# A change to a kernel

A Trainium2 kernel in Tile for eight cores. Each change is traced through the code before it is run; then its result is given, and at the end why.

## The inputs

From the reference program:

~~~python
kernel_name = 'mk_adaln_ffn_d2_seqx_r4_cb9d26'
~~~

The reference program's inputs, by name, type and shape, before any split over the cores:

~~~text
x: bfloat16 [4, 512, 256]
cond_8: bfloat16 [4, 8]
L0_cond_weight: bfloat16 [8, 256, 256]
L0_cond_mask: bfloat16 [256, 256]
L0_cond_bias: bfloat16 [256]
L0_ffn_router_w: bfloat16 [8, 256]
L0_ffn_expert_weights: bfloat16 [8, 256, 256]
L1_cond_W_base: bfloat16 [256, 256]
L1_cond_b_base: bfloat16 [256]
L1_cond_As: bfloat16 [8, 16, 256]
L1_cond_Bs: bfloat16 [8, 256, 16]
L1_ffn_gate_w: bfloat16 [256, 8]
L1_ffn_exp_gate: bfloat16 [8, 256, 352]
L1_ffn_exp_up: bfloat16 [8, 256, 352]
L1_ffn_exp_down: bfloat16 [8, 352, 256]
L1_ffn_sh_gate: bfloat16 [2, 256, 352]
L1_ffn_sh_up: bfloat16 [2, 256, 352]
L1_ffn_sh_down: bfloat16 [2, 352, 256]
~~~

## The kernel

This version passes the check below.

~~~python
from contextlib import ExitStack
from concourse import bass, mybir
from concourse.libnrt import (
    PhysicalAddress,
    get_dma_mask_from_physical,
    logical_to_physical_core_id,
)
BF = mybir.dt.bfloat16
F32 = mybir.dt.float32
ACT = mybir.ActivationFunctionType
OP = mybir.AluOpType
AX = mybir.AxisListType
CORES = [list(range(8))]
T = 256
D = 256
E = 8
F = 352
SENDS = (((0, 128), (128, 128)), ((0, 128), (128, 80), (208, 48)))
FCH = ((0, 128), (128, 128), (256, 96))
SLOTS = 128
REACH = 72
WIDE = (0, 128, F - 128)
def input_shard_spec():
    return {
        "x": (("core_a", "core_b"), "hbm", None),
        "L0_cond_weight": (None, ("core_a", "core_b", "hbm"), None),
        "L0_cond_mask": (("core_a", "core_b", "hbm"), None),
    }
def kernel(tc, ins, outs):
    nc = tc.nc
    out = outs[0]
    out_rows = out[:, :, :].flatten_outer_dims().rearrange("(r c p) d -> p r c d", r=8, p=128)
    PE, DVE, ACTE, SP = (mybir.EngineType.PE, mybir.EngineType.DVE, mybir.EngineType.Activation, mybir.EngineType.SP)
    POOL = mybir.EngineType.Pool
    with (
        tc.sbuf_pool(name="const", bufs=1) as cp,
        tc.sbuf_pool(name="wts", bufs=1) as wp,
        tc.sbuf_pool(name="work", bufs=1) as sb,
        tc.sbuf_pool(name="rot", bufs=6) as rot,
        tc.psum_pool(name="ps", bufs=7) as ps,
        tc.psum_pool(name="ps1", bufs=1) as ps1,
        tc.tile_pool(name="dram", bufs=1, space=bass.MemoryType.DRAM) as dp,
    ):
        with tc.manual_schedule(engines={PE, DVE, ACTE, SP, POOL}):
            fins, gath = _compute(tc, ins, cp, wp, sb, rot, ps, ps1, dp)
        pieces = [(c, d0, dn) for c, sends in enumerate(SENDS) for d0, dn in sends]
        with tc.collective(replica_groups=CORES, shared_outs=[b[:] for b in gath], sems=2 * len(pieces)) as cc:
            for arm in tc.SwitchCoreId([POOL, SP, ACTE], n=256):
                rank = arm.logical % 8
                if rank == 0:
                    cc.wait_entry_barrier(synchronizes=[b[:] for b in gath])
                    for c in range(2):
                        nc.gpsimd.dma_start(out=out_rows[:, 0, c], in_=fins[c][:])
                        for odd in (1, 0):
                            first = 0 if odd else 1
                            for m, (pc, d0, dn) in enumerate(pieces):
                                if pc == c:
                                    cc.wait_inc(
                                        cc.sems[2 * m + odd], (4 if odd else 3) * 8,
                                        acquire=[gath[c][:, first::2, d0 : d0 + dn]],
                                    )
                            (nc.sync if odd else nc.scalar).dma_start(
                                out=out_rows[:, 1 + first :: 2, c], in_=gath[c][:, first::2]
                            )
                    continue
                me = arm.pa.phys
                dst = logical_to_physical_core_id(arm.logical - rank, arm.node_id_4)
                mask_ = get_dma_mask_from_physical(me, dst)
                engines = [e for e in range(16) if mask_ >> e & 1][:8]
                pa = PhysicalAddress.from_phys(dst, node_id=arm.node_id_4)
                for m, (c, d0, dn) in enumerate(pieces):
                    cc.remote_dma(
                        gath[c][:, rank - 1, d0 : d0 + dn],
                        fins[c][:, d0 : d0 + dn],
                        remote_sem=cc.sems[2 * m + rank % 2],
                        pid=pa.pnc,
                        routing_id=pa.rid,
                        dma_engine_mask=sum(1 << e for e in engines),
                    )
def _compute(tc, ins, cp, wp, sb, rot, ps, ps1, dp):
    PE, DVE, ACTE = (mybir.EngineType.PE, mybir.EngineType.DVE, mybir.EngineType.Activation)
    nc = tc.nc
    v, a, t, g = nc.vector, nc.scalar, nc.tensor, nc.gpsimd
    warm = cp.tile([128, D], BF, name="warm")
    v.memset(warm[:], 1.0)
    ones = warm[:, 0:128]
    ident = cp.tile([128, 128], BF, name="ident")
    g.affine_select(
        out=ident[:], in_=ones, pattern=[[-1, 128]], compare_op=OP.is_equal, fill=0.0, base=0, channel_multiplier=1
    )
    rows = cp.tile([128, D], BF, name="rows")
    v.memset(rows[:], 0.0)
    g.dma_start(out=rows[E : E + 1], in_=ins["L0_cond_bias"].rearrange("(a p) -> a p", a=1))
    g.dma_start(out=rows[0:E], in_=ins["L0_ffn_router_w"][:, :])
    wball = [cp.tile([128, 8, 32], BF, name=f"wball{tt}") for tt in range(2)]
    exchange = ExitStack()
    cc = exchange.enter_context(tc.collective(replica_groups=CORES, shared_outs=[b[:] for b in wball], sems=2))
    yall = cp.tile([128, 4, E], BF, name="yall")
    nc.sync.dma_start(out=yall[:], in_=ins["cond_8"][:, :].unsqueeze(0).to_broadcast([128, 4, E]))
    wsl = cp.tile([128, 2, D], BF, name="wsl")
    a.dma_start(out=wsl[:], in_=ins["L0_cond_weight"].rearrange("e (o h) t -> (e o) h t", h=2))
    mask = cp.tile([32, D], BF, name="mask")
    nc.sync.dma_start(out=mask[:], in_=ins["L0_cond_mask"][:, :])
    xn = cp.tile([128, 2, D], BF, name="xn")
    a.dma_start(out=xn[:], in_=ins["x"][0].rearrange("(c p) d -> p c d", p=128))
    Bs = cp.tile([128, 2, E, 16], BF, name="Bs")
    we = wp.tile([128, 2, E, D], BF, name="we")
    def load_expert(h, c):
        nc.sync.dma_start(
            out=we[:, c, 2 * h : 2 * h + 2],
            in_=ins["L0_ffn_expert_weights"][2 * h : 2 * h + 2, c * 128 : c * 128 + 128, :].rearrange("e p o -> p e o"),
        )
    for h, c in ((0, 0), (1, 0), (2, 0)):
        load_expert(h, c)
    wbase = cp.tile([128, 2, D], BF, name="wbase")
    nc.sync.dma_start(out=wbase[:], in_=ins["L1_cond_W_base"].rearrange("(c p) t -> p c t", p=128))
    a.preload_act_table(ACT.Exp)
    idle = ps.tile([128, D], F32, name="big")
    def keep_warm(n):
        for _ in range(n):
            t.matmul(idle[:], lhsT=ones, rhs=warm[:], start=True, stop=True)
    keep_warm(11)
    by_row = ident[:].rearrange("p (e o) -> p o e", e=E)
    rsel = cp.tile([128, 16], F32, name="rsel")
    v.tensor_reduce(out=rsel[:], in_=by_row, axis=AX.X, op=OP.add)
    esel = cp.tile([128, E], F32, name="esel")
    v.tensor_reduce(out=esel[:], in_=ident[:].rearrange("p (e o) -> p e o", e=E), axis=AX.X, op=OP.add)
    ysel = cp.tile([128, 4, E], F32, name="ysel")
    v.tensor_tensor(out=ysel[:], in0=yall[:], in1=esel[:].unsqueeze(1).to_broadcast([128, 4, E]), op=OP.mult)
    ycol = cp.tile([128, 4], F32, name="ycol")
    v.tensor_reduce(out=ycol[:], in_=ysel[:], axis=AX.X, op=OP.add)
    yrep = cp.tile([128, 4, 16], BF, name="yrep")
    v.tensor_tensor(
        out=yrep[:], in0=rsel[:].unsqueeze(1).to_broadcast([128, 4, 16]),
        in1=ycol[:].unsqueeze(2).to_broadcast([128, 4, 16]), op=OP.mult,
    )
    pw = [ps.tile([128, 4, 16, 2], F32, name="big") for tt in range(2)]
    def weighted_rows(tt):
        for h in range(2):
            t.matmul(
                pw[tt][:, :, :, h], lhsT=wsl[:, h, tt * 128 : tt * 128 + 128], rhs=yrep[:], start=True, stop=True
            )
    tpm = ps1.tile([128, 2, 32], BF, name="tp")
    for tt in range(2):
        t.transpose(tpm[:, tt], mask[:, tt * 128 : tt * 128 + 128], ident[0:32, 0:32])
    maskT = cp.tile([128, 2, 32], BF, name="maskT")
    v.tensor_copy(maskT[:], tpm[:])
    weighted_rows(0)
    weighted_rows(1)
    keep_warm(1)
    send = [cp.tile([128, 4, 2, 32], BF, name=f"send{tt}") for tt in range(2)]
    for tt in range(2):
        v.tensor_tensor(
            out=send[tt][:],
            in0=pw[tt][:].rearrange("p b o h -> p b (o h)").unsqueeze(2).to_broadcast([128, 4, 2, 32]),
            in1=maskT[:, tt].unsqueeze(1).unsqueeze(1).to_broadcast([128, 4, 2, 32]),
            op=OP.mult,
        )
    a.copy(we[0:1, 1, 0, 0:1], send[0][0:1, 0, 0, 0:1])
    idx = cp.tile([128, 128, E], BF, name="idx")
    g.tensor_copy(idx[:], ident[:].unsqueeze(2).to_broadcast([128, 128, E]))
    spot = cp.tile([128, 2, 128], BF, name="spot")
    g.memset(spot[:], 0.0)
    sel = cp.tile([128, 2, 2, SLOTS, 4], BF, name="sel")
    ybc = cp.tile([128, E], BF, name="ybc")
    pid = g.partition_id()
    g.dma_start(out=ybc[:], in_=ins["cond_8"][bass.ds(pid // 2, 1), :].to_broadcast([128, E]))
    for tt in range(2):
        inc = cc.remote_dma_broadcast_einops(
            wball[tt][:], send[tt][:].rearrange("p b k f -> p (b k) f"), remote_sem=cc.sems[tt],
            rearrange="R p S f -> S p R f",
        )
    for tt in range(2):
        cc.wait_inc(cc.sems[tt], inc, acquire=[wball[tt][:]])
    exchange.close()
    for h, c in ((0, 1), (1, 1), (2, 1), (3, 0), (3, 1)):
        load_expert(h, c)
    for o in range(2):
        nc.sync.dma_start(out=Bs[:, o], in_=ins["L1_cond_Bs"][:, o * 128 : o * 128 + 128, :].rearrange("e p r -> p e r"))
    As = cp.tile([128, D], BF, name="As")
    nc.sync.dma_start(out=As[:], in_=ins["L1_cond_As"].rearrange("e r c -> (e r) c"))
    sgu = [[wp.tile([128, 2, F], BF, name=f"sgu{k}{i}") for i in range(2)] for k in range(2)]
    rgu = [wp.tile([128, 2, E, F], BF, name=f"rgu{k}") for k in range(2)]
    for i in range(2):
        for k, key in enumerate(("gate", "up")):
            nc.sync.dma_start(out=sgu[k][i][:], in_=ins["L1_ffn_sh_" + key][i].rearrange("(c p) f -> p c f", p=128))
    for e in range(E):
        for k, key in enumerate(("gate", "up")):
            nc.sync.dma_start(
                out=rgu[k][:, :, e], in_=ins["L1_ffn_exp_" + key][e].rearrange("(c p) f -> p c f", p=128)
            )
    sdn = [wp.tile([128, 3, D], BF, name=f"sdn{i}") for i in range(2)]
    rdn = wp.tile([128, E, 3, D], BF, name="rdn")
    spotd = dp.tile([E, T], BF, name="spotd")
    spots = sb.tile([128, E, T], BF, name="spots")
    def load_down(e):
        nc.sync.dma_start(out=rdn[:, e, 0:2], in_=ins["L1_ffn_exp_down"][e, 0:256].rearrange("(c p) d -> p c d", p=128))
        nc.sync.dma_start(out=rdn[32:128, e, 2], in_=ins["L1_ffn_exp_down"][e, 256:F])
    rows1 = cp.tile([128, D], BF, name="rows1")
    v.memset(rows1[:], 0.0)
    g.dma_start(out=rows1[0:1], in_=ins["L1_cond_b_base"].rearrange("(a p) -> a p", a=1))
    gw = cp.tile([128, 2, E], BF, name="gw")
    g.dma_start(out=gw[:], in_=ins["L1_ffn_gate_w"].rearrange("(c p) e -> p c e", p=128))
    rwT = sb.tile([128, 2, E], BF, name="rwT")
    b1T = sb.tile([128, 2, 1], BF, name="b1T")
    xT = sb.tile([128, 2, T], BF, name="xT")
    tpx = ps.tile([128, 2, T], BF, name="big")
    for d in range(2):
        for c in range(2):
            t.transpose(tpx[:, d, c * 128 : c * 128 + 128], xn[:, c, d * 128 : d * 128 + 128], ident[:])
    a.copy(xT[:], tpx[:])
    keep_warm(2)
    px = [ps.tile([128, 2, 128], F32, name="big") for c in range(2)]
    for c in range(2):
        for o in range(2):
            t.matmul(
                px[c][:, o], lhsT=xn[:, c, o * 128 : o * 128 + 128], rhs=ident[:], start=o == 0, stop=False,
                skip_group_check=True,
            )
    ph = [ps.tile([128, T], F32, name="big") for o in range(2)]
    for o in range(2):
        t.matmul(
            ph[o][:], lhsT=rows[:, o * 128 : o * 128 + 128], rhs=ident[:, E : E + 1].to_broadcast([128, T]),
            start=True, stop=False,
        )
    keep_warm(1)
    h0b = sb.tile([128, 2, T], BF, name="h0b")
    h0l = sb.tile([128, 2, T], BF, name="h0l")
    for tt in range(2):
        for o in range(2):
            t.matmul(
                ph[o][:], lhsT=wball[tt][:, 4 * o : 4 * o + 4].rearrange("p r f -> p (r f)"), rhs=xT[:, tt],
                start=False, stop=tt == 1,
            )
    tpr = ps1.tile([128, 2, 128], BF, name="tp")
    for o in range(2):
        t.transpose(tpr[:, o], rows[:, o * 128 : o * 128 + 128], ident[:])
    pwb = ps.tile([128, 2, D], F32, name="big")
    for c in range(2):
        for o in range(2):
            t.matmul(
                pwb[:, c, o * 128 : o * 128 + 128],
                lhsT=wbase[:, o, c * 128 : c * 128 + 128],
                rhs=ident[:],
                start=c == 0 and o == 0,
                stop=False,
                skip_group_check=True,
            )
    for o in range(2):
        a.copy(h0b[:, o], ph[o][:])
    a.copy(rwT[:], tpr[:, :, 0:E])
    for o in (0, 1):
        v.tensor_tensor(out=h0l[:, o], in0=ph[o][:], in1=h0b[:, o], op=OP.subtract)
    G0 = sb.tile([128, E, D], BF, name="G0")
    G1 = sb.tile([128, 4, D], BF, name="G1")
    dg1 = sb.tile([128, 128, 4], BF, name="dg1")
    pend = {}
    def expert_pair(c, e, halves=(0, 1)):
        if 0 in halves:
            pend[c, e] = ps.tile([128, 2, D], F32, name="big")
        pg = pend[c, e]
        for h in halves:
            t.matmul(pg[:], lhsT=h0b[:, h, c * 128 : c * 128 + 128], rhs=we[:, h, e : e + 2], start=h == 0, stop=h == 1)
    def expert_copy(c, e):
        a.copy(G0[:, e : e + 2], pend.pop((c, e))[:])
    m8 = sb.tile([128, 2, 8], F32, name="m80")
    yprod = sb.tile([128, E], F32, name="yprod")
    yown = sb.tile([128, 1], F32, name="yown")
    v.scalar_tensor_tensor(
        out=yprod[:], in0=ybc[:], scalar=1.0, in1=esel[:], op0=OP.mult, op1=OP.mult, accum_out=yown[:, 0:1]
    )
    dl = sb.tile([128, 2, 2, 8], F32, name="dl0")
    ex = sb.tile([128, 2, 2, 8], F32, name="ex0")
    mk0 = sb.tile([128, 2, E], F32, name="mk0")
    em = sb.tile([128, 2, E], F32, name="em0")
    s8 = sb.tile([128, 2, 1], F32, name="s80")
    r8 = sb.tile([128, 2, 1], F32, name="r80")
    s2 = sb.tile([128, 2, 1], F32, name="s20")
    den = sb.tile([128, 2, 1], F32, name="den0")
    rd = sb.tile([128, 2, 1], F32, name="rd0")
    w0 = sb.tile([128, 2, E], BF, name="w0")
    q = sb.tile([128, 2, E], F32, name="q0")
    rb = sb.tile([128, 2], F32, name="rb0")
    dg = sb.tile([128, 128, E], BF, name="dg0")
    dr = sb.tile([128, 2, 128], BF, name="dr0")
    h0s = sb.tile([128, E, 2, 128], BF, name="h0s")
    x1T = sb.tile([128, 2, T], BF, name="x1T")
    h1 = sb.tile([128, 2, T], BF, name="h1")
    chunk = [slice(c * 128, c * 128 + 128) for c in range(2)]
    wide = [128, 2, E]
    Asy = sb.tile([128, D], BF, name="Asy")
    g.tensor_scalar(out=Asy[:], in0=As[:], scalar1=yown[:, 0:1], scalar2=None, op0=OP.mult)
    slot = cp.tile([128, SLOTS, 4], BF, name="slot")
    g.iota(slot[:], pattern=[[1, SLOTS], [0, 4]], base=1, channel_multiplier=0, allow_small_or_imprecise_dtypes=True)
    upto = cp.tile([128, 128], BF, name="upto")
    g.affine_select(
        out=upto[:], in_=ones, pattern=[[1, 128]], compare_op=OP.is_ge, fill=0.0, base=0, channel_multiplier=-1
    )
    minus = cp.tile([128, 128], BF, name="minus")
    g.tensor_scalar(out=minus[:], in0=upto[:], scalar1=-1.0, scalar2=None, op0=OP.mult)
    lift = cp.tile([128, 128], BF, name="lift")
    g.memset(lift[:], 0.0)
    g.memset(lift[0:1], SLOTS + 1.0)
    keep = cp.tile([128, 1], F32, name="keep")
    g.memset(keep[:], 1.0)
    half = cp.tile([128, 1], F32, name="half")
    g.iota(half[:], pattern=[[0, 1]], base=1, channel_multiplier=1, allow_small_or_imprecise_dtypes=True)
    g.tensor_scalar(out=half[:], in0=half[:], scalar1=0.5, scalar2=None, op0=OP.mult)
    g.memset(sel[:, 0, :, REACH:], 0.0)
    g.memset(sel[:, 1, :, 0 : SLOTS - REACH], 0.0)
    gath = [wp.tile([128, 7, D], BF, name=f"gath{c}") for c in range(2)]
    for b in gath:
        g.memset(b[:], 0.0)
    g.memset(rdn[0:32, :, 2], 0.0)
    extra = sb.tile([128, 2, D], F32, name="extra")
    g.memset(extra[:], 0.0)
    expert_pair(0, 0, (0,))
    expert_pair(0, 2, (0,))
    expert_pair(0, 0, (1,))
    plg = ps1.tile([128, 2, E], F32, name="tp")
    for c in range(2):
        for n, (h_, o) in enumerate([(h0b, 0), (h0b, 1), (h0l, 0), (h0l, 1)]):
            t.matmul(plg[:, c], lhsT=h_[:, o, c * 128 : c * 128 + 128], rhs=rwT[:, o, 0:E], start=n == 0, stop=n == 3)
    expert_pair(0, 2, (1,))
    expert_pair(0, 4)
    expert_copy(0, 0)
    for c in range(2):
        v.max(out=m8[:, c], in_=plg[:, c])
    v.tensor_tensor(out=dl[:, :, 0], in0=plg[:], in1=m8[:, :, 0:1].to_broadcast(wide), op=OP.subtract)
    v.tensor_tensor(out=dl[:, :, 1], in0=m8[:], in1=m8[:, :, 0:1].to_broadcast(wide), op=OP.subtract)
    a.copy(G0[:, 2], pend[0, 2][:, 0])
    a.activation(ex[:, :, 0], dl[:, :, 0], ACT.Exp)
    a.activation(ex[:, :, 1], dl[:, :, 1], ACT.Exp)
    v.tensor_tensor(out=mk0[:], in0=plg[:], in1=m8[:, :, 1:2].to_broadcast(wide), op=OP.is_ge)
    a.copy(G0[:, 3], pend.pop((0, 2))[:, 1])
    v.tensor_tensor(out=em[:], in0=ex[:, :, 0], in1=mk0[:], op=OP.mult)
    v.tensor_reduce(out=s8[:], in_=ex[:, :, 0], axis=AX.X, op=OP.add)
    v.tensor_tensor(out=s2[:], in0=ex[:, :, 1, 0:1], in1=ex[:, :, 1, 1:2], op=OP.add)
    v.scalar_tensor_tensor(out=den[:], in0=s8[:], scalar=1e-6, in1=s2[:], op0=OP.mult, op1=OP.add)
    v.reciprocal(rd[:], den[:])
    v.tensor_tensor(out=w0[:], in0=em[:], in1=rd[:].to_broadcast(wide), op=OP.mult)
    for e in (0, 4):
        v.tensor_tensor(
            out=dg[:, :, e : e + 4], in0=idx[:, :, e : e + 4],
            in1=w0[:, 0, e : e + 4].unsqueeze(1).to_broadcast([128, 128, 4]), op=OP.mult,
        )
    v.tensor_tensor(
        out=dg1[:], in0=idx[:, :, 0:4], in1=w0[:, 1, 0:4].unsqueeze(1).to_broadcast([128, 128, 4]), op=OP.mult
    )
    v.reciprocal(r8[:], s8[:])
    for c in range(2):
        v.scalar_tensor_tensor(
            out=q[:, c], in0=w0[:, c], scalar=r8[:, c], in1=ex[:, c, 0], op0=OP.mult, op1=OP.mult,
            accum_out=rb[:, c : c + 1],
        )
    for c in range(2):
        v.tensor_scalar(out=dr[:, c], in0=ident[:], scalar1=rb[:, c : c + 1], scalar2=None, op0=OP.mult)
    expert_copy(0, 4)
    expert_pair(1, 0)
    expert_pair(1, 2)
    expert_pair(0, 6)
    tpb = ps1.tile([128, 4, 128], BF, name="tp")
    for c in range(2):
        t.transpose(tpb[:, c], Bs[:, c].rearrange("p e r -> p (e r)"), ident[:])
    for o in range(2):
        t.transpose(tpb[:, 2 + o], rows1[:, o * 128 : o * 128 + 128], ident[:])
    pb = ps.tile([128, 4, 128], F32, name="big")
    for k in range(4):
        t.matmul(
            pb[:, k], lhsT=w0[:, 1, k + 4 : k + 5].to_broadcast([128, 128]), rhs=ident[:], start=True, stop=True
        )
    a.copy(G1[:, 0:2], pend.pop((1, 0))[:])
    BsT = sb.tile([128, D], BF, name="BsT")
    a.activation(BsT[:], tpb[:, 0:2].rearrange("p c o -> p (c o)"), ACT.Copy, scale=2.0)
    a.copy(b1T[:], tpb[:, 2:4, 0:1])
    expert_copy(0, 6)
    a.copy(G1[:, 2:4], pend.pop((1, 2))[:])
    for k in range(4, E):
        v.tensor_tensor(
            out=h0s[:, k], in0=h0b[:, :, chunk[1]], in1=pb[:, k - 4].unsqueeze(1).to_broadcast([128, 2, 128]), op=OP.mult
        )
    def bias_and_out(c):
        for o in range(2):
            t.matmul(px[c][:, o], lhsT=ones, rhs=dr[:, c], start=False, stop=True, skip_group_check=True)
        a.copy(x1T[:, :, chunk[c]], px[c][:])
    def combine0(es):
        for e in es:
            for o in range(2):
                t.matmul(
                    px[0][:, o], lhsT=G0[:, e, chunk[o]], rhs=dg[:, :, e], start=False, stop=False,
                    skip_group_check=True,
                )
    def combine1(es):
        for e in es:
            for o in range(2):
                t.matmul(
                    px[1][:, o], lhsT=G1[:, e, chunk[o]], rhs=dg1[:, :, e], start=False, stop=False,
                    skip_group_check=True,
                )
    def scaled1(e):
        for o in range(2):
            for h in range(2):
                t.matmul(
                    px[1][:, o], lhsT=we[:, h, e, chunk[o]], rhs=h0s[:, e, h], start=False, stop=False,
                    skip_group_check=True,
                )
    def condition(c):
        p1 = ps.tile([128, 2, 128], F32, name="big")
        for o in range(2):
            for k in range(2):
                t.matmul(p1[:, o], lhsT=w1T[:, k, chunk[o]], rhs=x1T[:, k, chunk[c]], start=k == 0, stop=k == 1)
        v.tensor_tensor(
            out=h1[:, :, chunk[c]], in0=p1[:], in1=b1T[:].to_broadcast([128, 2, 128]), op=OP.add
        )
    combine0(range(6))
    for c in range(2):
        t.matmul(
            pwb[:, c], lhsT=Asy[:, c * 128 : c * 128 + 128], rhs=BsT[:], start=False, stop=True, skip_group_check=True
        )
    w1T = sb.tile([128, 2, D], BF, name="w1T")
    a.copy(w1T[:], pwb[:])
    combine0(range(6, E))
    bias_and_out(0)
    combine1(range(4))
    scaled1(4)
    a.preload_act_table(ACT.Silu)
    condition(0)
    for e in range(5, E):
        scaled1(e)
    bias_and_out(1)
    plg = ps1.tile([128, 4, E], F32, name="tp")
    shared = [[ps.tile([128, 2, T], F32, name="big") for f in range(3)] for i in range(2)]
    def logits(c):
        for o in range(2):
            t.matmul(plg[:, c], lhsT=h1[:, o, chunk[c]], rhs=gw[:, o], start=o == 0, stop=o == 1)
    def shared_gate_up(i, c, chunks=(0, 1, 2)):
        for f in chunks:
            f0, fn = FCH[f]
            for k, w_ in enumerate((sgu[0][i], sgu[1][i])):
                for d in range(2):
                    t.matmul(
                        shared[i][f][0:fn, k, chunk[c]],
                        lhsT=w_[:, d, f0 : f0 + fn],
                        rhs=h1[:, d, chunk[c]],
                        start=d == 0,
                        stop=d == 1,
                    )
    sact = [sb.tile([128, 3, T], BF, name=f"sact{i}") for i in range(2)]
    sgate = [sb.tile([128, 3, T], BF, name=f"sgate{i}") for i in range(2)]
    def silu_shared(i, f, c):
        fn = FCH[f][1]
        a.activation(sgate[i][0:fn, f, chunk[c]], shared[i][f][0:fn, 0, chunk[c]], ACT.Silu)
    def finish_shared(i, f, c, engine=v):
        fn = FCH[f][1]
        engine.tensor_tensor(
            out=sact[i][0:fn, f, chunk[c]], in0=sgate[i][0:fn, f, chunk[c]], in1=shared[i][f][0:fn, 1, chunk[c]],
            op=OP.mult,
        )
    lg1 = sb.tile([128, 2, E], F32, name="lg1")
    m81 = sb.tile([128, 2, 8], F32, name="m81")
    logits(0)
    v.tensor_copy(lg1[:, 0], plg[:, 0])
    v.max(out=m81[:, 0], in_=lg1[:, 0])
    shared_gate_up(0, 0)
    for f in range(3):
        silu_shared(0, f, 0)
    finish_shared(0, 0, 0)
    condition(1)
    finish_shared(0, 1, 0)
    finish_shared(0, 2, 0)
    shared_gate_up(1, 0)
    logits(1)
    for f in range(3):
        silu_shared(1, f, 0)
    h1t = sb.tile([128, 2, D], BF, name="h1t")
    tph = ps.tile([128, 2, D], BF, name="big")
    for c in range(2):
        for d in range(2):
            t.transpose(tph[:, c, chunk[d]], h1[:, d, chunk[c]], ident[:])
    v.tensor_copy(lg1[:, 1], plg[:, 1])
    v.max(out=m81[:, 1], in_=lg1[:, 1])
    mk = sb.tile([128, 2, E], BF, name="mk1")
    v.tensor_tensor(out=mk[:], in0=lg1[:], in1=m81[:, :, 1:2].to_broadcast([128, 2, E]), op=OP.is_ge)
    a.copy(h1t[:], tph[:])
    sm = sb.tile([128, 2, 1], F32, name="sm1")
    v.tensor_tensor(out=sm[:], in0=m81[:, :, 0:1], in1=m81[:, :, 1:2], op=OP.add)
    u1 = sb.tile([128, 2, E], F32, name="u1")
    v.scalar_tensor_tensor(
        out=u1[:], in0=lg1[:], scalar=2.0, in1=sm[:].to_broadcast([128, 2, E]), op0=OP.mult, op1=OP.subtract
    )
    finish_shared(1, 0, 0)
    th = sb.tile([128, 2, E], F32, name="th1")
    a.activation(th[:], u1[:], ACT.Tanh, scale=0.5)
    shared_gate_up(0, 1, (0, 1))
    t.matmul(plg[:, 2], lhsT=upto[:], rhs=mk[:, 0], start=True, stop=True)
    t.matmul(plg[:, 3], lhsT=lift[:], rhs=ones[:, 0:E], start=True, stop=False)
    t.matmul(plg[:, 3], lhsT=minus[:], rhs=mk[:, 1], start=False, stop=True)
    shared_gate_up(0, 1, (2,))
    shared_gate_up(1, 1, (0,))
    v.tensor_tensor(out=spot[:, :, 0:E], in0=plg[:, 2:4], in1=mk[:], op=OP.mult)
    count = sb.tile([128, 3, E], F32, name="count")
    v.tensor_copy(count[:, 0:2], plg[:, 2:4])
    finish_shared(1, 1, 0)
    reach = (slice(0, REACH), slice(SLOTS - REACH, SLOTS))
    def select(c, q_):
        v.tensor_tensor(
            out=sel[:, c, q_, reach[c]], in0=slot[:, reach[c]],
            in1=spot[:, c, 4 * q_ : 4 * q_ + 4].unsqueeze(1).to_broadcast([128, REACH, 4]), op=OP.is_equal,
        )
    xg = [sb.tile([128, 2, 128, 4], BF, name=f"xg{q_}") for q_ in range(2)]
    first = ps.tile([128, 2, T], F32, name="big")
    pxg = [[b[:].rearrange("p k t -> p (k t)") for b in (first, shared[0][0])],
           [b[:].rearrange("p k t -> p (k t)") for b in shared[0][1:]]]
    def gather(q_, ks=range(4)):
        for k in ks:
            c, d = (k % 2, k // 2) if q_ == 0 else (k // 2, k % 2)
            t.matmul(
                pxg[q_][d][:, 4 * reach[c].start : 4 * reach[c].stop], lhsT=h1t[:, c, chunk[d]],
                rhs=sel[:, c, q_, reach[c]].rearrange("p s e -> p (s e)"), start=c == 0, stop=c == 1, skip_group_check=True,
            )
    def gather_copy(q_, d, engine_copy):
        engine_copy(xg[q_][:, d].rearrange("p s e -> p (s e)"), pxg[q_][d])
    select(0, 0)
    w1 = sb.tile([128, 2, E], BF, name="w1")
    v.scalar_tensor_tensor(out=w1[:], in0=th[:], scalar=1.0, in1=mk[:], op0=OP.add, op1=OP.mult)
    g.tensor_tensor(out=count[:, 2], in0=count[:, 0], in1=count[:, 1], op=OP.subtract)
    g.tensor_scalar(out=count[:, 2], in0=count[:, 2], scalar1=SLOTS + 1.0, scalar2=None, op0=OP.add)
    g.tensor_scalar(out=count[:, 0], in0=count[:, 0], scalar1=float(SLOTS - REACH), scalar2=None, op0=OP.add)
    g.tensor_scalar(
        out=count[:, 1], in0=count[:, 1], scalar1=-1.0, scalar2=2.0 * SLOTS + 1 - REACH, op0=OP.mult, op1=OP.add
    )
    pt = ps1.tile([128, T], F32, name="tp")
    for c in range(2):
        t.matmul(pt[:, chunk[c]], lhsT=spot[:, c], rhs=ident[:], start=True, stop=True)
    shared_gate_up(1, 1, (1, 2))
    for f in range(3):
        silu_shared(0, f, 1)
    pts = sb.tile([E, T], BF, name="pts")
    a.activation(pts[:], pt[0:E], ACT.Copy, scale=0.5)
    g.dma_start(out=spotd[:], in_=pts[:])
    select(1, 0)
    finish_shared(0, 0, 1)
    select(0, 1)
    finish_shared(0, 1, 1)
    finish_shared(0, 2, 1)
    select(1, 1)
    for f in range(3):
        silu_shared(1, f, 1)
    gather(0)
    pws = ps1.tile([128, E], F32, name="tp")
    def slot_weights(es):
        for e in es:
            for c in range(2):
                t.matmul(
                    pws[:, e : e + 1], lhsT=sel[:, c, e // 4, :, e % 4], rhs=w1[:, c, e : e + 1], start=c == 0,
                    stop=c == 1,
                )
    gather_copy(0, 0, a.copy)
    gather_copy(0, 1, a.copy)
    finish_shared(1, 2, 0)
    for f in range(3):
        finish_shared(1, f, 1)
    def load_shared_down():
        for i in range(2):
            src = ins["L1_ffn_sh_down"][i]
            nc.sync.dma_start(out=sdn[i][:, 0:2], in_=src[0:256].rearrange("(c p) d -> p c d", p=128))
            nc.sync.dma_start(out=sdn[i][0:96, 2], in_=src[256:F])
    for e in range(E):
        load_down(e)
        if e == 5:
            nc.sync.dma_start(
                out=spots[:].rearrange("p e t -> p (e t)"),
                in_=spotd[:].rearrange("e t -> (e t)").unsqueeze(0).to_broadcast([128, E * T]),
            )
    load_shared_down()
    gather(1, (0,))
    slot_weights((0, 1))
    gather(1, (1,))
    slot_weights((2, 3))
    gather(1, (2, 3))
    slot_weights(range(4, E))
    wslot = sb.tile([128, E], F32, name="wslot")
    v.tensor_scalar(out=wslot[:], in0=pws[:], scalar1=0.5, scalar2=None, op0=OP.mult)
    most = sb.tile([128, 1], mybir.dt.int32, name="most")
    v.tensor_reduce(out=most[:], in_=count[:].rearrange("p k e -> p (k e)"), axis=AX.X, op=OP.max)
    gather_copy(1, 0, a.copy)
    gather_copy(1, 1, a.copy)
    act = [sb.tile([128, 3, 128], BF, name=f"act{e}") for e in range(E)]
    y1 = [sb.tile([128, D], BF, name=f"y1{e}") for e in range(E)]
    place = sb.tile([128, E, T], BF, name="place")
    def routed(e):
        q_, i = divmod(e, 4)
        pgu = [ps.tile([128, 3, 128], F32, name="big") for k in range(2)]
        for k in range(2):
            for d in range(2):
                for f, f0 in enumerate(WIDE):
                    t.matmul(
                        pgu[k][:, f], lhsT=rgu[k][:, d, e, f0 : f0 + 128], rhs=xg[q_][:, d, :, i],
                        start=d == 0 and f == 0, stop=d == 1, skip_group_check=True,
                    )
        s = rot.tile([128, 3, 128], BF, name="s3")
        a.activation(s[:], pgu[0][:], ACT.Silu)
        v.tensor_tensor(out=act[e][:], in0=s[:], in1=pgu[1][:], op=OP.mult)
    def down_routed(e):
        py = ps.tile([128, D], F32, name="big")
        for f in range(3):
            t.matmul(py[:], lhsT=act[e][:, f], rhs=rdn[:, e, f], start=f == 0, stop=f == 2)
        a.activation(y1[e][:], py[:], ACT.Copy, scale=wslot[:, e : e + 1])
    def place_tokens(es):
        v.tensor_scalar(out=place[:, es], in0=spots[:, es], scalar1=half[:, 0:1], scalar2=None, op0=OP.is_equal)
    steps = [(sact[i][0:fn, f], sdn[i][0:fn, f]) for i in range(2) for f, (_, fn) in enumerate(FCH)]
    fins = [sb.tile([128, D], BF, name=f"fin{c}") for c in range(2)]
    def start_part(c, d0, dn):
        acc = ps.tile([128, dn], F32, name="big")
        for d in range(2):
            lo, hi = max(d0, d * 128), min(d0 + dn, d * 128 + 128)
            if lo < hi:
                t.matmul(
                    acc[:, lo - d0 : hi - d0], lhsT=x1T[:, d, chunk[c]], rhs=ident[:, lo - d * 128 : hi - d * 128],
                    start=lo == d0, stop=False, skip_group_check=True,
                )
        return acc, c, d0, dn
    def down_shared(acc, c, d0, dn):
        for lhs, rhs in steps:
            t.matmul(
                acc[:], lhsT=lhs[:, chunk[c]], rhs=rhs[:, d0 : d0 + dn], start=False, stop=False, skip_group_check=True
            )
    def scatter(acc, c, d0, dn, es=range(E)):
        for e in es:
            t.matmul(
                acc[:], lhsT=place[:, e, chunk[c]], rhs=y1[e][:, d0 : d0 + dn], start=False, stop=e == E - 1,
                skip_group_check=True,
            )
    def anew():
        sel2 = sb.tile([128, SLOTS, 4], BF, name="sel2")
        xg2 = sb.tile([128, 2, SLOTS, 4], BF, name="xg2")
        silu2 = sb.tile([128, 3, SLOTS], BF, name="silu2")
        wslot2 = sb.tile([128, 2, E], F32, name="wslot2")
        act2 = [sb.tile([128, 3, SLOTS], BF, name=f"act2{k}") for k in range(2)]
        y2 = [sb.tile([128, 2, 128], BF, name=f"y2{k}") for k in range(2)]
        total = ps1.tile([128, 2, D], F32, name="tp")
        bank = [ps.tile([128, 512], F32, name="big") for k in range(2)]
        v.memset(keep[:], 0.0)
        for c in range(2):
            for d in range(2):
                t.matmul(
                    total[:, c, chunk[d]], lhsT=x1T[:, d, chunk[c]], rhs=ident[:], start=c == 0 and d == 0, stop=False,
                    skip_group_check=True,
                )
            for lhs, rhs in steps:
                t.matmul(total[:, c], lhsT=lhs[:, chunk[c]], rhs=rhs, start=False, stop=False, skip_group_check=True)
        def gather2(c, q_):
            v.tensor_tensor(
                out=sel2[:], in0=slot[:],
                in1=spot[:, c, 4 * q_ : 4 * q_ + 4].unsqueeze(1).to_broadcast([128, SLOTS, 4]), op=OP.is_equal,
            )
            for d in range(2):
                t.matmul(
                    bank[d][:], lhsT=h1t[:, c, chunk[d]], rhs=sel2[:].rearrange("p s e -> p (s e)"), start=True, stop=True
                )
                a.copy(xg2[:, d].rearrange("p s e -> p (s e)"), bank[d][:])
            for i in range(4):
                t.matmul(
                    bank[0][:, i : i + 1], lhsT=sel2[:, :, i], rhs=w1[:, c, 4 * q_ + i : 4 * q_ + i + 1], start=True,
                    stop=True,
                )
            v.tensor_scalar(
                out=wslot2[:, c, 4 * q_ : 4 * q_ + 4], in0=bank[0][:, 0:4], scalar1=0.5, scalar2=None, op0=OP.mult
            )
        def gate_up2(n):
            e = n % E
            for k in range(2):
                for f, f0 in enumerate(WIDE):
                    for d in range(2):
                        t.matmul(
                            bank[k][:, f * SLOTS : f * SLOTS + SLOTS], lhsT=rgu[k][:, d, e, f0 : f0 + 128],
                            rhs=xg2[:, d, :, e % 4], start=d == 0, stop=d == 1,
                        )
            a.activation(silu2[:].rearrange("p f s -> p (f s)"), bank[0][:, 0 : 3 * SLOTS], ACT.Silu)
            v.tensor_tensor(
                out=act2[n % 2][:].rearrange("p f s -> p (f s)"), in0=silu2[:].rearrange("p f s -> p (f s)"),
                in1=bank[1][:, 0 : 3 * SLOTS], op=OP.mult,
            )
        def down2(n):
            for d in range(2):
                for f in range(3):
                    t.matmul(
                        bank[d][:, 3 * SLOTS :], lhsT=act2[n % 2][:, f], rhs=rdn[:, n % E, f, chunk[d]], start=f == 0,
                        stop=f == 2,
                    )
            for d in range(2):
                a.activation(
                    y2[n % 2][:, d], bank[d][:, 3 * SLOTS :], ACT.Copy, scale=wslot2[:, n // E, n % E : n % E + 1]
                )
        def scatter2(n):
            c, e = divmod(n, E)
            t.matmul(
                total[:, c], lhsT=place[:, e, chunk[c]], rhs=y2[n % 2][:].rearrange("p d o -> p (d o)"), start=False,
                stop=n == 2 * E - 1, skip_group_check=True,
            )
        for n in range(2 * E + 2):
            if n < 2 * E:
                if n % 4 == 0:
                    gather2(n // E, n // 4 % 2)
                gate_up2(n)
            if 1 <= n <= 2 * E:
                down2(n - 1)
            if n >= 2:
                scatter2(n - 2)
        v.tensor_copy(extra[:], total[:])
    for e in range(E):
        routed(e)
        if e > 1:
            down_routed(e - 2)
        if e == 6:
            place_tokens(slice(0, 4))
            place_tokens(slice(4, 6))
        if e == 7:
            place_tokens(slice(6, 8))
        if e == 5:
            more = nc.values_load(
                most[127:128, 0:1], engines=[PE, DVE, ACTE], skip_runtime_bounds_check_because="it is only compared"
            )
    down_routed(E - 2)
    parts = [start_part(0, *cols) for cols in SENDS[0]]
    for part in parts:
        scatter(*part, range(5))
    down_routed(E - 1)
    down_shared(*parts[0])
    parts.append(start_part(1, *SENDS[1][0]))
    scatter(*parts[2], range(1))
    for part in parts[:2]:
        if part is parts[1]:
            down_shared(*part)
        scatter(*part, range(5, E))
    down_shared(*parts[2])
    scatter(*parts[2], range(1, E))
    for cols in SENDS[1][1:]:
        parts.append(start_part(1, *cols))
        down_shared(*parts[-1])
        scatter(*parts[-1])
    with tc.If(more > SLOTS):
        anew()
    for acc, c, d0, dn in parts:
        v.scalar_tensor_tensor(
            out=fins[c][:, d0 : d0 + dn], in0=acc[:], scalar=keep[:, 0:1], in1=extra[:, c, d0 : d0 + dn], op0=OP.mult,
            op1=OP.add,
        )
    return fins, gath
~~~

## The check

Each version is built for the chip and then run in the instruction-level simulator with its race detector on. The run must end, and the outputs must be finite and agree with the reference within bounds. A version can fail by a data race, a semaphore race, a deadlock, NaN or inf, wrong values, a read of memory that it has not written, or a refusal by the build. The simulator fills memory that was never written with NaN and refuses most reads of bytes that still belong to an earlier tile. Tile gives a tile its slot at its first write; tiles of one tag take their slots in the order in which the code first writes them, while other ready work may be reordered; a deadlock over slots is found when the kernel is built.

## Change 1, to the kernel above

~~~diff
--- before.py
+++ after.py
@@ -18,7 +18,7 @@
 SENDS = (((0, 128), (128, 128)), ((0, 128), (128, 80), (208, 48)))
 FCH = ((0, 128), (128, 128), (256, 96))
 SLOTS = 128
-REACH = 72
+REACH = 40
 WIDE = (0, 128, F - 128)
 def input_shard_spec():
     return {
~~~

### Trace

1. The diff has one hunk: `REACH = 72` becomes `REACH = 40`. It alters the two memsets of `sel`, the `reach` slices, the output shape of `select`, the PSUM columns written by `gather` into `pxg`, and the constants added to `count`. No semaphore, pool tag, tile shape or DMA uses it.

2. `sel` itself. `g.memset(sel[:, 0, :, REACH:], 0.0)` clears slots 40..127 of chunk 0, and `g.memset(sel[:, 1, :, 0 : SLOTS - REACH], 0.0)` clears slots 0..87 of chunk 1. `select(c, q_)` writes `sel[:, c, q_, reach[c]]`: slots 0..39 for c = 0 and 88..127 for c = 1. Is any slot left unwritten for `slot_weights`, which reads all 128 slots? No: 40 + 88 and 88 + 40 cover each chunk. The broadcast shape `[128, REACH, 4]` becomes [128, 40, 4] and matches both slices. This closes.

3. The overflow count. `count[:, 0]` gets +88, and `count[:, 1]` becomes 217 minus the count row. At row 127, expert counts n0 and n1 give n0 + 88 and 217 - (129 - n1) = n1 + 88. Either exceeds 128 when the chunk count exceeds 40, so `tc.If(more > SLOTS)` triggers for exactly the tokens that do not fit. `count[:, 2]` does not use REACH. The fallback condition stays consistent. With two experts of eight chosen per token, the mean is 32 per chunk, so `anew` may well run; the printed inputs do not settle it.

4. `gather`. Each matmul writes `pxg[q_][d][:, 4 * reach[c].start : 4 * reach[c].stop]`. Formerly c = 0 wrote columns 0..287 and c = 1 wrote 224..511, which overlap and cover 512 columns. Now c = 0 writes 0..159 and c = 1 writes 352..511. Does the lone c = 1 matmul with `start=c == 0`, thus False, go wrong? By the Trainium skill's PSUM page, the `first_mm` of c = 0 clears the written bits of the whole bank in the quadrants it writes, so c = 1 overwrites at its columns. The values there are right. For q_ = 0 the order k = 0, 1 is (c, d) = (0, 0), (1, 0); the last, k = 3, is (1, 1). For q_ = 1, k = 0, 1 are the c = 0 matmuls for both d, then c = 1. Each bank starts with c = 0.

5. Who writes columns 160..351? `gather_copy` runs `engine_copy(xg[q_][:, d].rearrange("p s e -> p (s e)"), pxg[q_][d])`, a read of all 512 columns. `pxg[0]` is built from `(first, shared[0][0])`. `first = ps.tile([128, 2, T], F32, name="big")` is a new tile whose only writers are the two matmuls of `gather(0)` with d = 0. Columns 160..351, that is 192 columns or 768 bytes per partition, have no writer under that name. Clearing written bits writes no data: the skill states that bytes of the region not written keep their old contents.

6. Which bytes lie there? Tag `big` has seven slots, used earlier by `idle`, `pw`, `tpx`, `px`, `ph`, `pwb` and the expert pairs, so `first` takes a reused slot. `gather_copy(0, 0, a.copy)` therefore reads bytes that belong to an earlier tile, or that were never written if the earlier occupant was narrower. Both are the same kind of failure. The copy is unconditional and precedes the `tc.If`, so `anew` cannot avert it.

7. The other three banks. `pxg[0][1]` is `shared[0][0]`, whose columns `shared_gate_up` filled on 128 partitions, so its gap holds finite old gate and up data under the same tile. `shared[0][1]` is likewise full. `shared[0][2]` was written with fn = 96 only, so partitions 96..127 of columns 160..351 have no writer in that tile, and `gather_copy(1, 1, a.copy)` meets the same fault later.

8. Would the stale slots matter for values? Slots 40..87 have zero `sel` weights, so `wslot` is 0 there, and no placed token uses them unless overflow occurs; finite garbage would be multiplied by zero. That would matter only if the read itself were allowed, which it is not.

9. Builder limits: every matmul writes 160 columns within one bank, no tile grows, and the slot order of `big` is unchanged. No new refusal or cycle appears.

10. Ranking: the read of 192 unwritten columns of `first` in `gather_copy(0, 0, a.copy)` is certain on every schedule and comes before the `shared[0][2]` read and any output comparison. The forecast is a refused read of memory the tile never wrote.

Verdict before the run: it reads memory that it has not written, or goes out of bounds (chance of passing: 3 in 100).

### Result

The version read memory that it had not written, or went out of bounds.

~~~text
concourse.bass_interp.WorkerFailure: Worker process crashed during simulation: 1 (exit code 1), 2 (exit code 1), 3 (exit code 1), 4 (exit code 1), 5 (exit code 1), 6 (exit code 1), 7 (exit code 1), 8 (exit code 1)
Worker 1 raised RuntimeError: Attempt to read data for psum tensor big_562 (id: 31) accessed memory that's potentially conflicting with
- big_520 (line 476, id: 30)
(The other workers' errors are in this exception's `raised`, and on stderr.)
~~~

## Trying a fix

Steps 5 and 6 found this: big_562 fits `first`, big_520 the slot's earlier tile, read by `gather_copy(0, 0, a.copy)` over columns 160..351. Step 7's gap in `shared[0][2]` is the same slip. The copy must stay within `reach`, and `xg` needs zeros between.

~~~diff
--- before.py
+++ after.py
@@ -509,4 +509,6 @@
         )
     xg = [sb.tile([128, 2, 128, 4], BF, name=f"xg{q_}") for q_ in range(2)]
+    for b in xg:
+        g.memset(b[:, :, REACH : SLOTS - REACH], 0.0)
     first = ps.tile([128, 2, T], F32, name="big")
     pxg = [[b[:].rearrange("p k t -> p (k t)") for b in (first, shared[0][0])],
@@ -520,5 +522,6 @@
             )
     def gather_copy(q_, d, engine_copy):
-        engine_copy(xg[q_][:, d].rearrange("p s e -> p (s e)"), pxg[q_][d])
+        for r in reach:
+            engine_copy(xg[q_][:, d, r].rearrange("p s e -> p (s e)"), pxg[q_][d][:, 4 * r.start : 4 * r.stop])
     select(0, 0)
     w1 = sb.tile([128, 2, E], BF, name="w1")
~~~

The two copies read columns 0..159 and 352..511, which `gather` writes in all four banks, and the memset fills slots 40..87 of both `xg` tiles, so `routed` reads finite data everywhere. Those slots have zero weight. No tile or PSUM slot is added. The remaining risk is `anew`: a chunk with more than 40 tokens for an expert now takes it, and a fault there would show only now. Its slots, weights and bank reads recount correctly. Chance of passing: 87 in 100.

The patched version passed the check.

The pass confirms that the narrower copies, with zeros in slots 40..87 of `xg`, remove the refused read; the patched version was not run on a chip. It cures the fault and keeps `REACH = 40`, giving up the single copy per bank for two and adding two Pool memsets. Neither hunk was tested alone, and the result does not show whether `anew` ran. `gather` could instead write all columns, since `sel` is zero outside `reach`.

## Why change 1 failed

The rule comes from the check's statement: most reads are refused where the bytes still belong to an earlier tile.

At 72 the two ranges that `gather` writes are columns 0..287 and 224..511. They overlap and cover the bank, which is what protected the same full-width copy.

On a chip the copy would return leftover bytes; the PSUM page says unwritten bytes keep old data. They feed slots whose `wslot` is 0, which makes finite leftovers harmless, but a leftover NaN or inf would not cancel. Not run.

The trace in hindsight. Step 5 decided it: the full-width copy against 192 unwritten columns of `first`. Recounted: 4 × 40 = 160, 4 × 88 = 352, 192 × 4 = 768 bytes; the limits of step 3 (+88 and 217) also agree.

Step 6 left the earlier owner open, and its list omits `tph`. The message names it: counted back from the patch's hunk headers, which put `xg` at line 510, line 476 is `tph = ps.tile([128, 2, D], BF, name="big")`. That tile holds 1024 bytes per partition, so it lies under fp32 columns 0..255 and its part of the gap is columns 160..255. Step 6 was too quick to call bytes past a narrower occupant never written: a still earlier tile of the slot may have written them. Step 8's harmlessness rests on the leftovers being finite, which no run shows.

The second fault, step 7's partitions 96..127 of `shared[0][2]`, does not appear in the message shown. The patched version does not have it: its copies read only the columns that `gather` writes, on 128 partitions.

To carry over. When a constant sets the ranges of several partial writes into a tile, in PSUM or SBUF, check that their union still covers every column and partition that a later read takes. Where it does not, check that an earlier write to the same tile filled the rest.
